# A change to a kernel

A Trainium2 kernel in raw Bass. Each change is traced through the code before it is run; then its result is given, and at the end why.

## The inputs

The reference program's inputs, by name, type and shape:

~~~text
L0_attn_a_x: float32 [4, 1024, 256]
L0_attn_a_w_qkv: float32 [256, 768]
L0_attn_a_w_out: float32 [256, 256]
L0_attn_a_ln_scale: float32 [16]
L0_attn_a_ln_bias: float32 [16]
L0_attn_b_delta: float32 [256, 16, 1]
L0_attn_b_alpha: float32 [256, 16, 1]
L0_attn_b_beta: float32 [256, 16, 1]
L0_attn_b_gamma: float32 [256, 16]
L0_ffn_gate_w: float32 [16, 256]
L0_ffn_w1: float32 [16, 352, 256]
L0_ffn_w2: float32 [16, 256, 176]
L0_ffn_shared_w1: float32 [704, 256]
L0_ffn_shared_w2: float32 [256, 352]
~~~

## The kernel

This version passes the check below. Parts that the changes do not touch are left out, as marked.

~~~python
from contextlib import ExitStack
import numpy as np
import concourse.bass as bass
from concourse import mybir
F32 = mybir.dt.float32
F32R = mybir.dt.float32r
BF16 = mybir.dt.bfloat16
ACT = mybir.ActivationFunctionType
ALU = mybir.AluOpType
AX = mybir.AxisListType
P = 128
B, N, E = 4, 1024, 256
H, D = 16, 16
KE = E // P
NT = N // P
# ... lines 16 to 23 left out
NX, TOPK, IH, SH = 16, 6, 176, 352
# ... lines 25 to 34 left out
def attention(nc, x, w_qkv, w_out, ln_affine, rope, ident_in, x1):
    ctx = ExitStack()
    with ctx:
        def sb(name, shape, dt=F32):
            return ctx.enter_context(nc.sbuf_tensor(name, shape, dt))
        def sem(name):
            return ctx.enter_context(nc.semaphore(name))
        psum = ctx.enter_context(nc.psum_tensor("attn_psum", [P, 8, 512], F32))
# ... lines 43 to 121 left out
        S = lambda n: psum[:, 2 * (n % 2):2 * (n % 2) + 2, :]
# ... lines 123 to 133 left out
        ITEMS = 2 * QUAD
        TOTAL = NU * ITEMS
        def item(n):
# ... lines 137 to 145 left out
        def turns(unit):
            b, odd = unit // 2, unit % 2
            at = {}
            if unit < NU - 1:
                early = 0 if unit < 0 else 4 if unit == 0 else 12
# ... lines 151 to 164 left out
        ORDER = sorted(((unit, *k) for unit in range(-1, NU + 1) for k in turns(unit)),
                       key=lambda k: ITEMS * k[0] + turns(k[0])[k[1:]])
# ... lines 167 to 175 left out
        FIRST, END = -ITEMS - 4, TOTAL + 30
# ... lines 177 to 179 left out
        def _(sp):
# ... lines 181 to 200 left out
            def place(w, j):
# ... lines 202 to 207 left out
                for part, rows in enumerate(((high, high, low), (high, low, high))[j]):
                    for c in range(4):
                        for half in range(2):
                            sp.dma_start(to[64 * half + D * part:64 * half + D * part + D, w % 2, c, :].bitcast(F32),
                                         rows[64 * half + D * c:64 * half + D * c + D, :]).then_inc(s_qk, 16)
# ... lines 213 to 236 left out
        def _(pool):
# ... lines 238 to 242 left out
            def token_rstd(b, g):
# ... lines 244 to 246 left out
                pool.tensor_tensor(r, mv[:, G * g:G * g + G, 1], eps[:], ALU.add).then_inc(s_eps, 1)
                pool.wait_ge(s_eps, n + 1)
                pool.tensor_tensor(r, r, neg_half[:, 0:G], ALU.pow).then_inc(s_rstd, 1)
            def causal(n):
# ... lines 251 to 253 left out
                if pool_squares(n):
                    pool.wait_ge(s_q1, n + 1)
                    pool.tensor_tensor(d, d, d, ALU.mult).then_inc(s_ad1, 1)
# ... lines 257 to 272 left out
        def _(act):
# ... lines 274 to 278 left out
            for k in range(KE):
                for half in range(2):
                    to, of = qk_columns(wq_h, k, half)
                    act.activation(to, of, ACT.Copy).then_inc(s_wh, 1)
            act.activation(wq_h[:, :, 2 * E:], wq_f[:, :, 2 * E:], ACT.Copy).then_inc(s_wh, 1)
            def square(n):
# ... lines 285 to 288 left out
                act.activation(a[:, n % RA, :, 0:width(u)], S(n)[:, :, 0:width(u)], ACT.Square).then_inc(s_q1, 1)
# ... lines 290 to 293 left out
            def keep_output(m):
# ... lines 295 to 297 left out
                act.activation(ot[:], OT(m % 2), ACT.Copy).then_inc(s_ot, 1)
            def high_rows(unit, i):
                act.wait_ge(s_t, TURN[unit, "XT", i] + 1)
                act.activation(xh[:, i // 2, i % 2, :], T(TURN[unit, "XT", i]), ACT.Copy).then_inc(s_xh, 1)
            def high_out(unit, i):
                act.wait_ge(s_t, TURN[unit, "AO", i] + 1)
                act.activation(at_h[:, i % 2, :], T(TURN[unit, "AO", i]), ACT.Copy).then_inc(s_aT, 1)
# ... lines 305 to 318 left out
            def values_in(unit, i):
# ... lines 320 to 323 left out
                act.activation(to, T(n).rearrange("p (h d) -> p h d", d=D), ACT.Copy).then_inc(s_ta, 1)
            for n in range(FIRST, END):
# ... lines 326 to 330 left out
                for unit, kind, i in turns_at(n):
# ... lines 332 to 335 left out
                    if kind == "C":
                        if unit < 0 and i == 0:
                            act.wait_ge(s_const, 16 * 10)
                            act.activation(wo_h[:], wo_f, ACT.Copy).then_inc(s_wh, 1)
# ... lines 340 to 352 left out
        def _(dve):
# ... lines 354 to 363 left out
            def normalise(b, i):
                if i % G == 0:
                    dve.wait_ge(s_rstd, NG * b + i // G + 1)
                dve.tensor_scalar(xa[:, i, :], xa[:, i, :], mv[:, i, 0:1], rstd[:, i:i + 1],
                                  ALU.subtract, ALU.mult).then_inc(s_xn, 1)
            def square(n):
# ... lines 370 to 373 left out
                dve.tensor_tensor(t, t, t, ALU.mult).then_inc(s_a, 1)
            def norm(m):
# ... lines 376 to 385 left out
                dve.tensor_tensor(to, o[:, :, :, 0:D], r.unsqueeze(3).to_broadcast([P, G, Q, D]),
                                  ALU.mult).then_inc(s_nrm, 1)
# ... lines 388 to 395 left out
            def rotate(unit, c):
# ... lines 397 to 405 left out
                dve.tensor_tensor(t[:, 1, :], bank, sines[:, GT * g:GT * g + GT], ALU.mult).then_inc(s_td, 1)
# ... lines 407 to 409 left out
            def standard(unit, c):
                n = TURN[unit, "R", c]
                dve.wait_ge(s_t, n + 1)
                dve.tensor_tensor(cs[:, c, :], cs[:, c, :], T(n), ALU.mult).then_inc(s_td, 1)
            def low(unit, c):
                dve.wait_ge(s_hi, 4 * (unit + 1) + c + 1)
                dve.scalar_tensor_tensor(out=cs[:, c, :].bitcast(F32R), in0=cs[:, c, :], scalar=affine[:, 1:2],
                                         in1=sq[:, c, :], op0=ALU.add, op1=ALU.subtract).then_inc(s_lo, 1)
            def residual(unit, y):
# ... lines 419 to 422 left out
                dve.tensor_tensor(t, t, T(TURN[unit, "Y", y]).rearrange("p (t e) -> p t e", e=E), ALU.add).then_inc(s_td, 1)
# ... lines 424 to 475 left out
        def _(pe):
# ... lines 477 to 498 left out
            def project(unit, c):
                w, j, g = unit + 1, c // 2, c % 2
                n = TURN[unit, "P", c]
                rows = 2 * (w // 2) - 2 if w >= 2 else -1
                pe.wait_ge(s_td, N_TD[TURN[rows, "XT", 3] + 1])
# ... lines 504 to 626 left out
                        variance(unit)
NEVER = (-2.0 ** 98, -2.0 ** 99, -2.0 ** 100)
def ffn_schedule(groups, blocks, gate_first, put_off):
    TT = 2 * NT
# ... lines 631 to 637 stand in the diff
    roots, units, gathers, done, pos, landed = [], [], [], {}, {}, {}
    left = [("R", g, i) for g in range(len(groups)) for i in range(blocks[g])]
    close_at, shared_at, last_r = {}, {}, {}
    soon, norms = [], []
    late = [("S", q, 0, 0) for q in put_off]
    pool_t, dve_t, t, n, split, running = float(FIRST), float(FIRST), float(FIRST), FIRST, 0, None
# ... lines 644 to 649 left out
    def add(ready, rank, *job):
        jobs.append((ready, rank, len(jobs) + len(pos), job))
    def allowed(job):
        kind = job[0]
        if kind == "stat":
            return sum(k[0] == "norm" and pos[k] < n for k in pos) > len(order) - 4
        if kind == "places":
            return job[1] == 0 or ("weights", job[1] - 1) in pos
        return True
    def free(q):
        held = [p for p in (*range(4), *range(NT, q + NT)) if p % 5 == (q + NT) % 5][-1:]
        return all(landed.get(group[p], 1e9) <= t for p in held)
# ... lines 662 to 666 left out
    def finished(job):
        pos[job] = n
        kind, *key = job
        if kind == "stat":
            roots.append((dve_t, job))
        elif kind == "norm" and key[0] == 0:
            if key[1] + 3 < NT:
                add(t + 4, 0, "stat", 0, key[1] + 3)
        elif kind == "norm" and key[0] == 1:
            add(t + 2, 2, "lag", key[1])
        elif kind == "lag":
            at_act.setdefault(n + 1, []).append(("silu", key[0]))
            add(t + 2.5, 2, "conv", key[0])
        elif kind == "conv":
            add(t, 2, "stat", 2, key[0])
        elif kind == "choose":
            g = group[key[0]]
            if key[0] == groups[g][-1]:
                at_pe.setdefault(n + 1, []).append(("ranks", g))
                add(t + 2, 1, "places", g)
        elif kind == "places":
            g = key[0]
            units.extend((dve_t + 0.5, "scatter", q, b) for q in groups[g] for b in range(B))
            at_pe.setdefault(n + 1, []).append(("experts", g))
            add(t + 2, 1, "table", g)
            add(t, 1, "shift", g)
        elif kind == "shift":
            at_act.setdefault(n + 1, []).append(("exp", key[0]))
# ... lines 695 to 709 stand in the diff
    sums_at = {}
    waiting = []
    while True:
        item = None
        if n >= 0:
            q = len(start)
            if items and items[-1][0] == "S" and items[-1][2:] != (B - 1, 1):
                _, q0, b0, h0 = items[-1]
                item = ("S", q0, b0, 1) if h0 == 0 else ("S", q0, b0 + 1, 0)
            elif items and items[-1][0] == "L" and items[-1][2] != B - 1:
                item = ("L", items[-1][1], items[-1][2] + 1)
            elif q < TT and pos.get(("norm", 0, q) if q < NT else ("norm", 2, q - NT), 1e9) + 4 <= n:
                start[q] = n
                item = ("L", q, 0) if q in gate_first else ("S", q, 0, 0)
                if q in gate_first and q not in put_off:
                    soon.append(("S", q, 0, 0))
            elif soon:
                item = soon.pop(0)
            elif left and landed.get(left[0][1], 1e9) + 3 <= t:
                item = left.pop(0)
                if not left or left[0][1] != item[1]:
                    last_r[item[1]] = n
            elif not left and len(start) == TT and late:
                item = late.pop(0)
        if n >= 0 and item is None and (left or len(start) < TT):
            t += 0.25
        else:
            if item is not None:
                if item[0] == "S" and item[3] == 0 and item[1] not in gate_first or item[0] == "L":
# ... lines 739 to 744 stand in the diff
            for q in [q for q in close_at if close_at[q] + 1 == n and (q % 1 == 0) and (items[close_at[q]][2] == B - 1)]:
                add(t, 1, "choose", q)
                del close_at[q]
            if norms and norms[0][0] <= t and (norms[0][1][1] != 1 or free(norms[0][1][2])) and not at_act.get(n):
                job = norms.pop(0)[1]
                at_act[n], at_act[n + 1] = [(*job, 0)], [(*job, 1)]
                n += 1
                finished(job)
                n -= 1
# ... lines 754 to 760 stand in the diff
                if running is None:
                    for r in [r for r in waiting if r[0] <= dve_t][:1]:
                        q, b = r[1:]
                        if b == 0 and q not in sums_at:
# ... lines 765 to 771 stand in the diff
                    able = [j for j in jobs if j[0] <= dve_t and allowed(j[3])]
                    if not able:
                        break
                    pick = min(able, key=urgency)
                    jobs.remove(pick)
                    running = [pick[3], 0]
                    if pick[3][0] == "stat":
                        order.append(pick[3])
                job, i = running
                at_dve.setdefault(n, []).append((*job, i))
                dve_t += parts(job)[i]
                running[1] += 1
                if running[1] == len(parts(job)):
                    running = None
                    finished(job)
            for q in range(TT):
# ... lines 788 to 794 stand in the diff
            t += (0.25 if item and item[0] == "L" else 1.0) + extra
            n += 1
        while pool_t <= t:
            if roots and roots[0][0] <= pool_t:
                _, job = roots.pop(0)
                pool.append(("root", *job[1:]))
                pool_t += 1.5
                norms.append((pool_t + 0.7, ("norm", *job[1:])))
                continue
            if units and units[0][0] <= pool_t:
                _, what, q, b = units.pop(0)
                pool.append((what, q, b))
# ... lines 807 to 810 left out
            ok = gathers and gathers[0][0] <= pool_t and all(landed.get(g, 1e9) <= pool_t for g in alias)
            if ok:
                _, what, q, b = gathers[0]
                j = B * q + b - 4
                ok = j < 0 or pos.get(("rows", j // B, j % B), 1e9) < n
            if ok:
                gathers.pop(0)
                pool.append((what, q, b))
                pool_t += 3.5
                waiting.append((pool_t + 1.7, q, b))
                continue
            pool_t += 0.1
    return items, start, at_dve, at_act, at_pe, pool, {k[1:]: i for i, k in enumerate(order)}, pos, sums_at, FIRST, n + 6
def feed_forward(nc, x1, w1, w2, gate, taps_in, ident_in, weights_t, x3, out):
    ctx = ExitStack()
    with ctx:
        def sb(name, shape, dt=F32):
            return ctx.enter_context(nc.sbuf_tensor(name, shape, dt))
        def sem(name):
            return ctx.enter_context(nc.semaphore(name))
        psum = ctx.enter_context(nc.psum_tensor("ffn_psum", [P, 8, 512], F32))
        U32, I32 = mybir.dt.uint32, mybir.dt.int32
        xs = SLOTS
        ys = [nc.dram_tensor(f"ys{i}", (BLOCKS_MAX * P, E), F32, kind="Internal").ap() for i in range(3)]
        shared = nc.dram_tensor("ysh", (2, B, NT, P, E), F32, kind="Internal").ap()
        TT = 2 * NT
        GROUPS = [range(0, 3), range(3, 6), range(6, 8), range(8, 11), range(11, 14), range(14, 16)]
# ... lines 838 to 844 stand in the diff
        is_r = lambda n: items[n][0] == "R"
        full = lambda n: items[n][0] != "L"
        own_x = lambda n: items[n][0] != "S" or items[n][3] == 0
        closes = lambda n: is_r(n) or items[n][0] == "S" and items[n][3] == 1
        late = lambda n: items[n][0] == "S" and items[n][1] in PUT_OFF
        gates = lambda n: items[n][0] == "L" or items[n][0] == "S" and items[n][3] == 0 and items[n][1] not in GATE_FIRST
        TIX, OIX, RIX, FIX, LIX = ([sum(f(i) for i in range(n)) for n in range(NI + 1)]
# ... lines 852 to 857 left out
        LAST = {g: max(n for n in range(NI) if items[n][:2] == ("R", g)) for g in range(len(GROUPS))}
        S_LAST = {q: items.index(("S", q, B - 1, 1)) for q in range(TT)}
        by_time = lambda table: {n: [k for k in table if table[k] == n] for n in set(table.values())}
# ... lines 861 to 864 left out
        before = sb("before", [P, P], F32R)
        ones = sb("ones", [P, P], F32R)
        taps = sb("taps_sb", [P, LAGS, E])
        rows = sb("rows", [P, 24, E])
        xn5 = sb("xn5", [P, 5, B, E])
        acc = sb("acc", [P, 3, B, E])
        ysh = sb("ysh_sb", [P, 2, B, E])
# ... lines 872 to 874 left out
        sg = sb("sg", [P, 2, IH])
        ac = sb("ac", [P, 2, 240])
        ah = sb("ah", [P, 2, E], F32R)
        al = sb("al", [P, 2, E], F32R)
# ... lines 879 to 881 left out
        rstd = sb("f_rstd", [P, 4, B])
        bias = sb("f_bias", [P, 4, B])
        zero = sb("f_zero", [P, B])
        eps = sb("f_eps", [P, B])
        neg_half = sb("f_half", [P, B])
        pad = sb("f_pad", [P, 1])
        warm = sb("warm", [P, 1])
        rest = sb("rest", [P, B, NX + 2])
        top = sb("top", [P, B, 8])
        MB = 3 * B
        lg = sb("lg", [P, 2, MB, NX + 2])
        mx = sb("mx", [P, MB])
        mask = sb("mask", [P, 2, MB, NX], F32R)
# ... lines 895 to 898 left out
        wt = sb("wt", [P, 3, MB, TOPK])
# ... lines 900 to 907 left out
        lag = sb("lag", [P, 3, E])
        pick = lag[:].rearrange("p i e -> p (i e)")[:, 0:B * TOPK * NX].rearrange("p (b k e) -> p b k e", b=B, k=TOPK)
        scratch = acc[:, 2].rearrange("p b e -> p (b e)")
# ... lines 911 to 913 left out
        diag = rows[:, 20:24].rearrange("p b e -> p (b e)")
        xn = lambda q: rows[:, 4 * (q - 4):4 * (q - 4) + 4] if 4 <= q < NT else xn5[:, q % 5]
        stage = lambda i: ysh[:, i % 4 // 2, 2 * (i % 2):2 * (i % 2) + 2]
        rowset = lambda q, b: rows[:, 6 * ((B * q + b) % 4):6 * ((B * q + b) % 4) + 6]
        local = lambda q, b: B * (q - GROUPS[GROUP[q]][0]) + b
# ... lines 919 to 926 left out
        AT = lambda n: psum[:, 4 + n % 2, 0:E]
        Y = lambda m: psum[:, 6 + m % 2, 0:E]
        RANK = lambda nb: psum[:, 3, 0:nb * NX]
# ... lines 930 to 936 stand in the diff
        s_w1 = sem("f_w1")
        s_acc = [sem(f"f_acc{i}") for i in range(3)]
        s_ysh = [sem(f"f_ysh{i}") for i in range(2)]
# ... lines 940 to 945 left out
        def stored(engine, n):
            for i in range(NY):
                engine.wait_ge(s_ys[i], 16 * len(range(i, OIX[n + 1], NY)))
# ... lines 949 to 953 left out
        EXPERTS = [NX, NX + 1, *range(NX)]
        LOADS = [sum(1 for r in ((0, P), (P, IH), (P, IH)) for _ in pieces(e * IH + r[0], e * IH + r[1])) for e in EXPERTS]
        LANDED = [16 * sum(LOADS[i % 4:i + 1:4]) for i in range(len(EXPERTS))]
        W1_LOADS = [sum(1 for _ in pieces(e * IH, e * IH + IH)) for e in EXPERTS]
        block = ctx.enter_context(nc.Block())
        @block.sync
        def _(sp):
            tile_rows = lambda dram, q: dram[:, q % NT, :, :].rearrange("b p e -> p b e")
            def load_rows(q):
                if q >= 3:
                    sp.wait_ge(s["xn"], q - 2)
                sp.dma_start(acc[:, q % 3], tile_rows(x1, q)).then_inc(s_acc[q % 3], 16)
# ... lines 966 to 996 left out
            def block_out(n):
                m = OIX[n]
                sp.wait_ge(s["y"], m + 1)
                if is_r(n):
                    _, g, i = items[n]
                    if i == 0 and g >= 3:
                        sp.wait_ge(s["sum1"], B * (GROUPS[g - 3][-1] + 1))
                    to = ys[g % 3][i * P:i * P + P, :]
                else:
                    _, q, b, _ = items[n]
                    to = shared[q // NT, b, q % NT]
                sp.dma_start(to, yo[:, m % NY]).then_inc(s_ys[m % NY], 16)
            def summands(q):
                use = NT + q
                before_ = q - 3
                if before_ < 0:
                    sp.wait_ge(s["xn"], use - 2)
                else:
                    if before_ < NT:
                        sp.wait_ge(s["xn"], NT + before_ + 1)
                    sp.wait_ge(s_out[use % 3], 16 * (before_ // 3 + 1))
# ... lines 1018 to 1020 left out
                sp.dma_start(acc[:, use % 3], tile_rows(x3 if q >= NT else x1, q)).then_inc(s_acc[use % 3], 16)
                if q in PUT_OFF:
                    return
                stored(sp, S_LAST[q])
                if 2 <= q < NT + 2:
                    sp.wait_ge(s["sum3"], q - 1)
                sp.wait_ge(s["wl"], 2 * len(EXPERTS))
                if q >= 2:
                    sp.wait_ge(s["sum1"], B * (q - 1))
                sp.dma_start(ysh[:, q % 2], tile_rows(shared[q // NT], q)).then_inc(s_ysh[q % 2], 16)
# ... lines 1031 to 1036 stand in the diff
            load_rows(0)
            sp.dma_start(ident[:], ident_in).then_inc(s["const"], 16)
            sp.dma_start(taps_raw, taps_in).then_inc(s["taps_in"], 16)
            for k in range(KE):
# ... lines 1041 to 1045 left out
            for i in range(2):
                down_rows(i)
            sp.wait_ge(s["taps_d"], 1)
            sp.wait_ge(s["taps_a"], 3)
# ... lines 1050 to 1059 stand in the diff
                for q in LOADS_AT.get(n, ()):
                    load_rows(q)
                if 0 <= n + 4 < NI and is_r(n + 4):
                    block_rows(n + 4)
                if 0 <= n - 5 < NI and closes(n - 5) and not late(n - 5):
                    block_out(n - 5)
                for q in OUTS.get(n, ()):
                    rows_out(q)
                for q in SUMS.get(n, ()):
                    summands(q)
            for i in range(3):
                sp.wait_ge(s_out[i], 16 * len([q for q in range(TT) if (NT + q) % 3 == i]))
        @block.gpsimd
        def _(pool):
# ... lines 1074 to 1077 left out
            for i, lo in enumerate((0, 64)):
                pool.wait_ge(s["made"], 4 + i)
                pool.memset(ysh[lo:lo + 16].rearrange("p a b e -> p (a b e)"), 0.0).then_inc(s["made"], 1)
            pool.wait_ge(s["made"], 6)
            pool.memset(warm[:], 0.0).then_inc(s["made"], 1)
# ... lines 1083 to 1088 left out
            pool.memset(zero[:], 0.0).then_inc(s["zero"], 1)
            pool.wait_ge(s["zero"], 1)
            def root(which, q):
                k = ROOT[which, q]
                pool.wait_ge(s["stat"], k + 1)
                r, minus = rstd[:, k % 4], bias[:, k % 4]
                pool.tensor_tensor(r, mv[:, k % 4, :, 1], eps[:], ALU.add).then_inc(s["eps"], 1)
                pool.tensor_tensor(minus, zero[:], mv[:, k % 4, :, 0], ALU.subtract).then_inc(s["minus"], 1)
# ... lines 1097 to 1099 left out
                pool.wait_ge(s["minus"], k + 1)
                pool.tensor_tensor(minus, minus, r, ALU.mult).then_inc(s["root"], 1)
# ... lines 1102 to 1111 left out
            def gather(q, b):
# ... lines 1113 to 1118 left out
                if j >= 4:
                    pool.wait_ge(s["sum1"], j - 3)
# ... lines 1121 to 1124 left out
            for what, i, j in POOL:
                if what == "root":
                    root(i, j)
                elif what == "scatter":
# ... lines 1129 to 1132 left out
        def _(act):
            def high(n):
# ... lines 1135 to 1138 left out
                act.activation(xt[:, i % 3], XT, ACT.Copy).then_inc(s["x"], 1)
            def silu(n):
# ... lines 1141 to 1144 left out
                act.activation(sg[:, f % 2], GU(n)[:, 0:IH], ACT.Silu).then_inc(s["sg"], 1)
            def high_act(n):
# ... lines 1147 to 1149 left out
                    act.wait_ge(s["d"], f - 1)
                act.activation(ah[:, f % 2], AT(f), ACT.Copy).then_inc(s["ah"], 1)
            def output(n):
                m = OIX[n]
# ... lines 1154 to 1160 stand in the diff
                    act.wait_ge(s_ys[m % NY], 16 * (m // NY))
                act.activation(yo[:, m % NY], Y(m), ACT.Copy).then_inc(s["y"], 1)
            def exp(g):
                act.wait_ge(s["sm"], g + 1)
                t = lg[:, g % 2, 0:B * len(GROUPS[g]), 0:NX]
                act.activation(t, t, ACT.Exp).then_inc(s["ex"], 1)
                act.activation(warm[:], warm[:], ACT.Silu)
            def conv_silu(q):
                act.wait_ge(s["conv"], q + 1)
                z = ysh[:, q % 2]
                act.activation(z, z, ACT.Silu).then_inc(s["silu"], 1)
            def norm(which, q, part):
                k, of = ROOT[which, q], acc[:, (q if which == 0 else NT + q) % 3]
                to = xn(q if which == 0 else NT + q)
                if part == 0:
                    act.wait_ge(s["root"], k + 1)
                    if which == 1:
                        for p in [p for p in (*range(4), *range(NT, q + NT)) if p % 5 == (q + NT) % 5][-1:]:
                            act.wait_ge(s_sc[GROUP[p]], SCATTERED[GROUP[p]])
                for b in (2 * part, 2 * part + 1):
                    last = act.activation(to[:, b], of[:, b], ACT.Identity, scale=rstd[:, k % 4, b:b + 1], bias=bias[:, k % 4, b:b + 1])
                    last.then_inc(s["norm"], 1)
                if part and which != 1:
                    act.wait_ge(s["norm"], B * k + B)
                    act.activation(warm[:], warm[:], ACT.Copy).then_inc(s["xn"], 1)
            def split(i):
                act.wait_ge(s_stage[i % 4], LANDED[i])
                to = w2_of(EXPERTS[i])
                act.activation(to[:, 0:E], stage(i)[:, 0], ACT.Copy).then_inc(s["wh"], 1)
                act.activation(to[:, 2 * E:3 * E], stage(i)[:, 1], ACT.Copy).then_inc(s["wh"], 1)
            act.wait_ge(s["taps_in"], 16)
            act.activation(tw[:, 0:2], tw[:, 0:2], ACT.Sigmoid).then_inc(s["taps_a"], 1)
            act.wait_ge(s["made"], 11)
            act.activation(before[:], tri, ACT.Copy).then_inc(s["taps_a"], 1)
            act.activation(ones[:], tri, ACT.Identity, scale=0.0, bias=1.0).then_inc(s["taps_a"], 1)
            for r in range(2):
                act.wait_ge(s["taps_p"], r + 1)
                act.activation(taps[:, 2 * r:2 * r + 2], psum[:, r, :].rearrange("p (m e) -> p m e", e=E), ACT.Copy).then_inc(s["taps_a"], 1)
            act.activation(warm[:], warm[:], ACT.Silu)
            done = 0
            for n in range(FIRST, END):
                if 0 <= n < NI and full(n):
# ... lines 1203 to 1209 stand in the diff
                    output(n - 3)
                if 0 <= n - 1 < NI and full(n - 1):
                    high_act(n - 1)
                for what, *key in at_act.get(n, ()):
                    if what == "exp":
                        exp(*key)
                    elif what == "norm":
                        norm(*key)
                    else:
                        conv_silu(*key)
        @block.vector
        def _(dve):
            links = [0]
            def link(ins):
                links[0] += 1
                ins.then_inc(s["link"], 1)
                dve.wait_ge(s["link"], links[0])
            def link_apart(ins):
                link(ins)
                dve.memset(pad[:], 0.0)
            def tap_columns():
                sd, sa, be, ga = (tw[:, i] for i in range(4))
                dve.wait_ge(s["taps_a"], 1)
                link(dve.tensor_tensor(sa, sd, sa, ALU.mult))
                link(dve.tensor_tensor(be, be, ga, ALU.mult))
                link(dve.tensor_tensor(be, be, sa, ALU.mult))
                link(dve.tensor_scalar(be, be, float(1.0 / 16) ** 0.5, None, ALU.mult))
                link(dve.tensor_scalar(sa, sa, -1.0, 1.0, ALU.mult, ALU.add))
# ... lines 1238 to 1246 left out
            def split(i):
                to = w2_of(EXPERTS[i])
                dve.wait_ge(s["wh"], 2 * i + 2)
                dve.tensor_tensor(to[:, E:2 * E], stage(i)[:, 0], to[:, 0:E].bitcast(F32), ALU.subtract).then_inc(s["wl"], 1)
                rem = to[64:P, 2 * E:3 * E]
                dve.tensor_tensor(rem, stage(i)[64:P, 1], rem.bitcast(F32), ALU.subtract).then_inc(s["wl"], 1)
            def summed(which, q):
                return acc[:, (q if which == 0 else NT + q) % 3]
            def stat(which, q, part):
                k, of = ROOT[which, q], summed(which, q)
                if part == 0:
                    if k >= 4:
                        dve.wait_ge(s["norm"], B * (k - 3))
                    if which == 0:
                        dve.wait_ge(s_acc[q % 3], 16 * (q // 3 + 1))
                    else:
                        dve.wait_ge(s["sum1" if which == 1 else "sum3"], B * q + B if which == 1 else q + 1)
# ... lines 1264 to 1272 left out
            def product(n):
                dve.wait_ge(s["g"], n + 1)
                u = GU(n)
                if full(n):
                    dve.wait_ge(s["sg"], FIX[n] + 1)
                if gates(n):
                    q, b = items[n][1:3]
                    dve.tensor_copy(lg[:, GROUP[q] % 2, local(q, b), 0:NX], u[:, WE:WE + NX]).then_inc(s["lgc"], 1)
                if full(n):
# ... lines 1282 to 1286 left out
                    dve.tensor_tensor(to[:, 0:IH], t, u[:, IH:2 * IH], ALU.mult).then_inc(s["m"], 1)
            def low_act(n):
                f = FIX[n]
                dve.wait_ge(s["ah"], f + 1)
                dve.tensor_tensor(al[:, f % 2], AT(f), ah[:, f % 2].bitcast(F32), ALU.subtract).then_inc(s["al"], 1)
# ... lines 1292 to 1307 left out
            def places(g, part):
# ... lines 1309 to 1331 left out
                else:
# ... lines 1333 to 1335 left out
                    dve.tensor_scalar(idx[:, g % 3, 0:nb], slots[:, 0:nb], -1.0, None, ALU.add).then_inc(s["idx"], 1)
            def shift(g, part):
                nb = B * len(GROUPS[g])
                t = lg[:, g % 2, 0:nb, 0:NX]
                link(dve.reduce_max(mx[:, 0:nb], t, AX.X))
                dve.tensor_tensor(t, t, mx[:, 0:nb].unsqueeze(2).to_broadcast([P, nb, NX]), ALU.subtract).then_inc(s["sm"], 1)
            def weights(g, part):
                nb = B * len(GROUPS[g])
                if part == 0:
                    t, m = lg[:, g % 2, 0:nb, 0:NX], mx[:, 0:nb]
                    dve.wait_ge(s["ex"], g + 1)
                    link(dve.reduce_sum(m, t, AX.X))
                    link(dve.reciprocal(m, m))
                    link(dve.tensor_tensor(comb[:, 0:nb], t, m.unsqueeze(2).to_broadcast([P, nb, NX]), ALU.mult))
                    link(dve.tensor_tensor(comb[:, 0:nb], comb[:, 0:nb], mask[:, g % 2, 0:nb].bitcast(F32), ALU.mult))
                    return
                lo = (part - 1) // 2 * B
                shape = [P, B, TOPK, NX]
                if part % 2:
                    link(dve.tensor_tensor(pick, slot[:, lo:lo + B].unsqueeze(2).to_broadcast(shape),
                                           slots[:, lo:lo + B, 0:TOPK].unsqueeze(3).to_broadcast(shape), ALU.is_equal))
                    link(dve.tensor_tensor(pick, pick, comb[:, lo:lo + B].unsqueeze(2).to_broadcast(shape), ALU.mult))
                else:
                    link(dve.reduce_sum(wt[:, g % 3, lo:lo + B], pick, AX.X))
            def table_out(g, part):
                dve.wait_ge(s["tb"], g + 1)
                if g >= 3:
                    dve.wait_ge(s["g"], LAST[g - 3] + 1)
# ... lines 1364 to 1386 stand in the diff
                if part == 0:
                    dve.wait_ge(s["norm"], B * ROOT[1, q] + B)
                    dve.wait_ge(s["taps_a"], 5)
                    link(dve.tensor_tensor(z, y, over(0, B), ALU.mult))
                elif part == 1:
                    link(dve.tensor_tensor(lag[:], y[:, 0:3], over(1, 3), ALU.mult))
                elif part == 2:
                    link(dve.tensor_tensor(z[:, 1:], z[:, 1:], lag[:], ALU.add))
                else:
                    m, count = (2, 2) if part == 3 else (3, 1)
                    t = lag[:, 0:count]
                    link(dve.tensor_tensor(t, y[:, 0:count], over(m, count), ALU.mult))
                    last = dve.tensor_tensor(z[:, m:], z[:, m:], t, ALU.add)
                    if part == 3:
                        link(last)
                    else:
                        last.then_inc(s["conv"], 1)
            def add_convolution(q, part):
                dve.wait_ge(s["silu"], q + 1)
                t = acc[:, (NT + q) % 3]
                dve.tensor_tensor(t, t, ysh[:, q % 2], ALU.add).then_inc(s["sum3"], 1)
            tap_columns()
            done = 0
            for n in range(FIRST, END):
                if 0 <= n - 2 < NI and full(n - 2):
# ... lines 1412 to 1418 stand in the diff
                    if what == "stat":
                        stat(*key)
                    elif what == "choose":
                        choose(*key)
                    elif what == "places":
                        places(*key)
                    elif what == "table":
                        table_out(*key)
                    elif what == "shift":
                        shift(*key)
                    elif what == "weights":
                        weights(*key)
                    elif what == "rows":
# ... lines 1432 to 1437 stand in the diff
        def _(pe):
            def taps_to_all():
                pe.wait_ge(s["taps_d"], 1)
# ... lines 1441 to 1447 left out
            def transpose_rows(n):
# ... lines 1449 to 1455 left out
                else:
                    q, b = items[n][1:3]
                    pe.wait_ge(s["xn"], q + 1)
                    of = xn(q)[:, b]
# ... lines 1460 to 1493 left out
            def transpose_act(n):
                f = FIX[n]
                pe.wait_ge(s["m"], f + 1)
                if f >= 2:
                    pe.wait_ge(s["al"], f - 1)
# ... lines 1499 to 1501 left out
            def down(n):
                m, f = OIX[n], FIX[n]
                pe.wait_ge(s["al"], f + 1)
# ... lines 1505 to 1509 left out
                if is_r(n) and RIX[n] == 0:
                    pe.wait_ge(s["wl"], 2 * len(EXPERTS))
# ... lines 1512 to 1616 left out
~~~

## The check

Each version is built for the chip and then run in the instruction-level simulator with its race detector on. The run must end, and the outputs must be finite and agree with the reference within bounds. A version can fail by a data race, a semaphore race, a deadlock, NaN or inf, wrong values, a read of memory that it has not written, or a refusal by the build. The simulator fills memory that was never written with NaN and refuses most reads of bytes that still belong to an earlier tile.

## Change 1, to the kernel above

~~~diff
--- before.py
+++ after.py
@@ -631,7 +631,7 @@
     group = {q: g for g, tiles in enumerate(groups) for q in tiles}
     alias = {group[q] for q in range(4, NT)}
     COST = {"stat": (0.4, 0.45, 0.3), "choose": (0.4, 0.55), "table": (0.05,), "shift": (0.3,),
-            "rows": (0.45, 0.45, 0.45, 0.2), "lag": (0.55, 0.45, 0.45, 0.6, 0.4), "conv": (0.55,)}
+            "rows": (0.45, 0.45, 0.45, 0.2), "lag": (0.55, 0.45, 0.45, 0.6, 0.4), "conv": (0.55,), "more": (0.55,)}
     FIRST, SPLITS = -10, NX + 2
     items, start, at_dve, at_act, at_pe, pool, order = [], {}, {}, {}, {}, [], []
     jobs = [(FIRST + 1.0 + q, 0, q, ("stat", 0, q)) for q in range(3)]
@@ -695,15 +695,18 @@
             add(t + 3, 1, "weights", key[0])
         elif kind == "rows" and key[1] == B - 1 and key[0] < NT:
             add(t, 2, "stat", 1, key[0])
+        if kind == "rows" and key[1] == B - 1 and key[0] in put_off:
+            add(max(t, shared_at.get(key[0], 1e9) + 5), 2, "more", key[0])
     def sums_from(q):
         before = q - 3
         need = [pos.get(("norm", 0, NT + q - 3), 1e9)] if before < 0 else []
         if before >= 0:
-            need.append(pos.get(("norm", 2, before), 1e9) if before < NT else pos.get(("rows", before, B - 1), 1e9) + 3)
+            need.append(pos.get(("norm", 2, before), 1e9) if before < NT else
+                        pos.get(("more", before) if before in put_off else ("rows", before, B - 1), 1e9) + 5)
         if q >= 2:
             need.append(pos.get(("conv", q - 2) if q - 2 < NT else ("rows", q - 2, B - 1), 1e9))
         if q >= NT:
-            need.append(pos.get(("conv", q - NT), 1e9) + 3)
+            need.append(pos.get(("conv", q - NT), 1e9) + 5)
         if q not in put_off:
             need.append(shared_at.get(q, 1e9) + 7)
         return max(need) + 1
@@ -739,6 +742,8 @@
                     close_at[item[1]] = n
                 if item[0] == "S" and item[2:] == (B - 1, 1):
                     shared_at[item[1]] = n
+                    if ("rows", item[1], B - 1) in pos and item[1] in put_off:
+                        jobs[:] = [(t + 5 if j[3] == ("more", item[1]) else j[0], *j[1:]) for j in jobs]
                 items.append(item)
             for g in [g for g in last_r if last_r[g] + 6 == n]:
                 gathers.extend((t, "gather", q, b) for q in groups[g] for b in range(B))
@@ -754,7 +759,7 @@
             dve_t = max(dve_t, t + 0.4)
             if item is not None and item[0] != "L":
                 dve_t += 0.44 + (0.08 if item[0] == "S" and item[3] == 0 else 0)
-            if split < SPLITS and (n in (FIRST + 2, FIRST + 3) or n > 0 and n % 2 == 0):
+            if split < SPLITS and (n in (FIRST + 2, FIRST + 3) or n > 0 and n % 4 == 2):
                 dve_t += 0.38
                 split += 1
             while dve_t < t + 1.8:
@@ -765,7 +770,7 @@
                             if sums_from(q) > n:
                                 break
                             sums_at[q] = max(sums_from(q), FIRST)
-                        if b == 0 and n < sums_at[q] + 4 or q in put_off and shared_at.get(q, 1e9) + 3 > n:
+                        if b == 0 and n < sums_at[q] + 4:
                             break
                         waiting.remove(r)
                         add(dve_t, 3, "rows", q, b)
@@ -788,7 +793,7 @@
                 if q not in sums_at and sums_from(q) <= n:
                     sums_at[q] = n
             if not (left or late or soon or norms or jobs or roots or units or gathers or waiting or running) and len(start) == TT \
-                    and ("rows", TT - 1, B - 1) in pos:
+                    and ("more", TT - 1) in pos:
                 break
             extra = 0.7 if any(w[0] == "ranks" for w in at_pe.get(n, ())) else 0.0
             t = max(t, dve_t - 2.45)
@@ -838,7 +843,7 @@
         GROUP = {q: g for g, tiles in enumerate(GROUPS) for q in tiles}
         NBK = [(TOPK * B * P * len(tiles) + NX * (P - 1)) // P for tiles in GROUPS]
         WE = 2 * IH
-        PUT_OFF = (TT - 2, TT - 1)
+        PUT_OFF = range(TT - 4, TT)
         GATE_FIRST = (*GROUPS[0], *PUT_OFF)
         items, START, at_dve, at_act, at_pe, POOL, ROOT, POS, SUMS_AT, FIRST, END = ffn_schedule(GROUPS, NBK, GATE_FIRST, PUT_OFF)
         NI = len(items)
@@ -930,7 +935,7 @@
         COUNT = psum[:, 3, E:E + NX]
         EXPERT = psum[0:1, 3, 2 * E - P:2 * E]
         names = """const made wh wl taps_in taps_a taps_v taps_d taps_p stat eps root xn lgc sm ex mask rank idx tb tab
-                   t x g sg m a ah al d y link sum1 lags conv silu sum3 zero minus norm""".split()
+                   t x g sg m a ah al d y link sum1 lags conv silu sum3 more zero minus norm""".split()
         s = {n: sem("f_" + n) for n in names}
         s_stage = [sem(f"f_stage{i}") for i in range(4)]
         s_ws = sem("f_ws")
@@ -1031,6 +1036,8 @@
             def rows_out(q):
                 if q < NT:
                     sp.wait_ge(s["sum3"], q + 1)
+                elif q in PUT_OFF:
+                    sp.wait_ge(s["more"], q + 1 - PUT_OFF[0])
                 else:
                     sp.wait_ge(s["sum1"], B * q + B)
                 sp.dma_start(tile_rows(x3 if q < NT else out, q), acc[:, (NT + q) % 3]).then_inc(s_out[(NT + q) % 3], 16)
@@ -1050,10 +1057,10 @@
             load_rows(2)
             early = 2
             SUMS = by_time(SUMS_AT)
-            OUTS = by_time({q: POS["conv", q] + 1 if q < NT else POS["rows", q, B - 1] + 1 for q in range(TT)})
+            OUTS = by_time({q: POS["conv", q] + 3 if q < NT else POS[("more", q) if q in PUT_OFF else ("rows", q, B - 1)] + 3 for q in range(TT)})
             LOADS_AT = by_time({q: POS["norm", 0, q - 3] + 1 for q in range(3, NT)})
             for n in range(FIRST, END):
-                for i in ([early] if n % 2 and early < len(EXPERTS) else []):
+                for i in ([early] if n % 4 == 1 and early < len(EXPERTS) else []):
                     gate_up_rows(i)
                     down_rows(i)
                     early += 1
@@ -1154,7 +1161,10 @@
                 act.wait_ge(s["d"], FIX[n] + 1)
                 if late(n):
                     _, q, b, _ = items[n]
-                    act.wait_ge(s["sum1"], B * (q - 1))
+                    if q - 2 in PUT_OFF:
+                        act.wait_ge(s["more"], q - 1 - PUT_OFF[0])
+                    else:
+                        act.wait_ge(s["sum1"], B * (q - 1))
                     act.activation(ysh[:, q % 2, b], Y(m), ACT.Copy).then_inc(s["y"], 1)
                     return
                 if m >= NY:
@@ -1203,7 +1213,7 @@
                     silu(n)
                 if 0 <= n + 2 < NI and own_x(n + 2):
                     high(n + 2)
-                if n in (FIRST + 1, FIRST + 2) or (n > 0 and n % 2 and done < len(EXPERTS)):
+                if n in (FIRST + 1, FIRST + 2) or (n > 0 and n % 4 == 1 and done < len(EXPERTS)):
                     split(done)
                     done += 1
                 if 0 <= n - 3 < NI and closes(n - 3):
@@ -1364,23 +1374,28 @@
                 dve.tensor_copy(table[:, g % 3], EXPERT).then_inc(s["tab"], 1)
             def add_rows(q, b, part):
                 g, j, use = GROUP[q], B * q + b, NT + q
-                sums = acc[:, use % 3, b], ysh[:, q % 2, b]
+                sums = acc[:, use % 3, b], rowset(q, b)[:, 1] if q in PUT_OFF else ysh[:, q % 2, b]
                 if part == 0:
                     if b == 0:
                         dve.wait_ge(s_acc[use % 3], 16 * (use // 3 + 1))
-                    if q in PUT_OFF:
-                        dve.wait_ge(s["y"], OIX[items.index(("S", q, b, 1))] + 1)
-                    elif b == 0:
+                    if b == 0 and q not in PUT_OFF:
                         dve.wait_ge(s_ysh[q % 2], 16 * (q // 2 + 1))
                     dve.wait_ge(s_rows[j % 4], 16 * TOPK * (j // 4 + 1))
                 if part == 3:
                     dve.tensor_tensor(sums[0], sums[0], sums[1], ALU.add).then_inc(s["sum1"], 1)
                     return
                 for k in (2 * part, 2 * part + 1):
-                    t = sums[k % 2]
-                    last = dve.scalar_tensor_tensor(out=t, in0=rowset(q, b)[:, k], scalar=wt[:, g % 3, local(q, b), k:k + 1],
-                                                    in1=t, op0=ALU.mult, op1=ALU.add)
+                    t, row, weight = sums[k % 2], rowset(q, b)[:, k], wt[:, g % 3, local(q, b), k:k + 1]
+                    if k == 1 and q in PUT_OFF:
+                        last = dve.tensor_scalar(t, row, weight, None, ALU.mult)
+                    else:
+                        last = dve.scalar_tensor_tensor(out=t, in0=row, scalar=weight, in1=t, op0=ALU.mult, op1=ALU.add)
                 link(last)
+            def add_shared(q, part):
+                dve.wait_ge(s["y"], OIX[items.index(("S", q, B - 1, 1))] + 1)
+                dve.wait_ge(s["sum1"], B * q + B)
+                t = acc[:, (NT + q) % 3]
+                dve.tensor_tensor(t, t, ysh[:, q % 2], ALU.add).then_inc(s["more"], 1)
             def lag_sum(q, part):
                 y, z = xn(q + NT), ysh[:, q % 2]
                 over = lambda m, count: taps[:, m].unsqueeze(1).to_broadcast([P, count, E])
@@ -1412,7 +1427,7 @@
                     low_act(n - 2)
                 if 0 <= n < NI:
                     product(n)
-                if n in (FIRST + 2, FIRST + 3) or (n > 0 and n % 2 == 0 and done < len(EXPERTS)):
+                if n in (FIRST + 2, FIRST + 3) or (n > 0 and n % 4 == 2 and done < len(EXPERTS)):
                     split(done)
                     done += 1
                 for what, *key in at_dve.get(n, ()):
@@ -1432,6 +1447,8 @@
                         add_rows(*key)
                     elif what == "lag":
                         lag_sum(*key)
+                    elif what == "more":
+                        add_shared(*key)
                     else:
                         add_convolution(*key)
         @block.tensor
~~~

### Trace

1. The hunks in order.
 - COST gains "more" (0.55).
 - `finished` adds a "more" job after the last rows of a put-off q, and the `sums_from` margins grow to 5.
 - Placing the last S item of q re-times its pending "more" job.
 - The scheduler's split cost moves from `n % 2 == 0` to `n % 4 == 2`.
 - The shared-output condition on rows of put-off q goes, and the loop ends on ("more", 15).
 - PUT_OFF becomes 12..15 (NT = 8, TT = 16).
 - Semaphore `more` is added.
 - `rows_out` waits on it for put-off q, and OUTS moves to +3.
 - SP's early weight loads move from odd n to `n % 4 == 1`.
 - Act's late output waits on `more` for q = 14, 15.
 - Act's `split` moves to `n % 4 == 1`.
 - `add_rows` accumulates odd terms in `rowset[:,1]`, and `add_shared` is new.
 - DVE's `split` moves to `n % 4 == 2`, and the dispatch gains "more".

2. `add_rows` for put-off q. At k=1, `tensor_scalar(t, row, weight, None, ALU.mult)` scales rowset row 1 in place; k=3 and k=5 add onto it, and part 3 folds it into acc. The bytes were written by the gather, awaited by `s_rows[j % 4]`. The slot's next gather is guarded by `pool.wait_ge(s["sum1"], j - 3)`, and sum1 is raised by part 3, the last reader. The operands are SBUF fp32 with a [P,1] scalar, which is a legal form for VectorE.

3. ysh for late outputs. Is ysh[:,0] free when q=12 writes it? The wait is sum1 >= 4*11 = 44, which means rows of q=10 are finished, and they were its last reader. For q=13 the wait is 48, for q=11. For q=14 it is more >= 1 (q=12 finished), and for q=15 more >= 2. `add_shared` waits for `y` of the last S item of q and for sum1 >= B*q+B before reading. Both counters are raised in order by one engine each. The reuse is ordered.

4. acc. `rows_out(12)` waits for more >= 1. `summands(15)` waits for s_out of q=12. In the schedule `need` for q=15 holds more(12)+5, and OUTS is more+3, so SP issues the output first. xn5 slots of 12..15 are 2, 3, 4, 0, and no later tile takes them, so postponing S(12) and S(13) keeps their rows.

5. Could "more" be emitted too early on DVE? For q=14, S(14,3,1) falls 24 items after the last R. By the schedule's costs, its rows finish about one or two items before that, so the job takes the `t + 5` path. The margin is thin, but no failure is shown.

6. Split pace. SP starts the loop with `early = 2`; there are len(EXPERTS) = 18 experts. FIRST = -10. The old odd n gave -9, -7, ..., so the 16 remaining loads were issued by n = 21. The new `n % 4 == 1` gives -7, -3, 1, 5, ..., and expert 17 is issued at n = 53. Act's split 17 comes at n = 61 and DVE's at n = 62. Early trips: split 2 at Act n=1 needs the load at SP n=-7, and split 4 at n=9 needs the load at n=1. These agree.

7. Which waits demand all the splits? PE's `down` for the first R waits for wl >= 36. R items come only when `soon` is empty, after 12 L, 24 soon S, and the S items of q=3..7 whose norms arrive in time. That is about 76 items, past n = 62, so this one does not block.

8. The other wait is on SP itself, in `summands`: `sp.wait_ge(s["wl"], 2 * len(EXPERTS))`, i.e. 36, reached for every q that is not put off. SP is one queue: if it meets this before n = 53, the remaining loads stand behind it. When is SUMS_AT[0]? It needs `shared_at(0) + 7`, the pos of norm(0,5), and then +1.

9. The schedule by hand. Before n=0, t equals n.
 - Stat 0 ends at dve_t = -7.45, the root runs about -7.4 to -5.9, and the norm is ready at -5.2, so it is placed at n=-5 with pos -4.
 - Norm 1 gets pos -2 and norm 2 pos 0.
 - L items of q=0, 1, 2 then fill n = 0..11 at 0.25 of t each, so t is about 3 at n=12. DVE work there does not push t, since dve_t - 2.45 stays below it.
 - Stat(0,3) becomes ready at t = -1 and ends at about 0.55. Its root ends at about 2.1 and its norm is ready at about 2.8, so norm(0,3) is placed at n=12 with pos 13.
 - At n=12, q=3 is not eligible: it needs pos + 4 <= n. The next branch takes `soon.pop(0)` = S(0). Its 8 items take n = 12..19, so shared_at[0] = 19.

10. So sums_from(0) = max(norm(0,5), 19+7) + 1. Stat 5 runs about n=20..21 and its norm lands around n=26 to 27, so the value, and what `sums_at[q] = n` records, is about 27. Is that figure sensitive? For S(0) to be late enough, norm(0,3) would need pos <= 8, while t is only 2 at n=8 and the norm is ready at 2.8. Some scheduler lines (urgency, parts) are left out, but the shift needed is large: sums_at[0] would have to reach 53.

11. SP at n=27. Loads issued by then are at -7, -3, 1, ..., 25: nine of them, experts 2..10. `summands(0)` issues the acc load, then waits for wl >= 36. Experts 11..17 are never loaded, because their `gate_up_rows`/`down_rows` follow on the same SP queue. If Act gets that far, its `split(11)` waits on `s_stage[3]` for bytes never issued, and DVE's split waits for `wh`; wl stops at 22. The cycle closes: SP waits for wl, wl for Act's split, and Act for SP. In the old pace all loads were issued at n=21, before 27, so SP could wait while DVE reached its last split at n=32.

12. Weighing. The ysh, acc and rowset changes are ordered by waits. The slower pace of SP's loads puts seven of them behind a wait that depends on them, on every execution order. The forecast is a hang, with the thin timing of "more" for q=14 (step 5) a distant second.

Verdict before the run: it deadlocks (chance of passing: 12 in 100).

### Result

The version deadlocked.

~~~text
DeadlockException: Deadlock detected!
simulate(): machine quiescent with 20 timeline(s) still parked — deadlock:
  Core 0: SP waits for DVE, DVE waits for ACT, ACT waits for SP.
  Core 0: SP is stuck at I-7748 (DMACopy, kernel.py:1035): f_wl (Sem141) is 22 and must
~~~

## Trying a fix

Step 11 found this. Line 1035 is the `ysh` DMA in `summands`, held by its wait for `wl` 36; `f_wl` is 22, so eleven splits ran, experts 0..10. The cut message names the same SP, DVE, ACT cycle. The schedule must place summands after DVE's last split, n = 62.

~~~diff
--- before.py
+++ after.py
@@ -709,5 +709,5 @@
             need.append(pos.get(("conv", q - NT), 1e9) + 5)
         if q not in put_off:
-            need.append(shared_at.get(q, 1e9) + 7)
+            need.append(max(shared_at.get(q, 1e9) + 7, 4 * SPLITS - 8))
         return max(need) + 1
     sums_at = {}
~~~

With SPLITS = 18, no ordinary summands precede n = 65. SP has issued expert 17 at n = 53, and the splits at 61 and 62 need nothing behind the wait. Rows of q = 0 need 87 R blocks first, so they come later anyway. The slow pace and `ysh` guard stay. The remaining risk is a fault the hang hid, above all the placing of `more` for q = 14 or an early load wait in left-out lines. Chance of passing: 73 in 100.

The patched version failed with a data race.

~~~text
RaceCondition: Single-core race (core 0)
READ(warm) without proper synchronization with prior op WRITE(warm) which is Activation instruction #720, but this READ is only synchronized with Activation instructions through #719.
Prior Instruction I-13050 : ACT Activation wait:S[f_norm]>=32 out=[dt.float32@warm_set:[[1, 128], [1, 1]]] in=[dt.float32@warm_set:[[1, 128], [1, 1]], 0, 1, 0] func=ActivationFunctionType.Copy  update:S[f_xn]++1
Current Instruction I-13065 : ACT Activation out=[dt.float32@warm_set:[[1, 128], [1, 1]]] in=[dt.float32@warm_set:[[1, 128], [1, 1]], 0, 1, 0] func=ActivationFunctionType.Silu 
Prior Instruction Traceback:
  File 
~~~

### A second try, on top of the first

The first fault is gone: SP is no longer parked, and a race the hang likely hid now shows. `f_norm` >= 32 is B*k+B with k = 7, so I-13050 is `norm`'s `warm` Copy that raises `xn`. I-13065, the Silu on `warm` in `exp`, reads what it wrote. Act's own wait covers only through #719, the last normalising activation; the Copy is #720. Nothing Act waits for between them counts the Copy. Spacing from another engine's wait had ordered them; the changed split pace and costs likely moved `exp` next to this `norm`. The repair tried here orders Act's earlier `warm` writes before every Silu in `exp`. The Exp just before it raises `ex` and follows the Copy in Act's program, so waiting for `ex` suits any placement. `norm` already waits this way before its own Copy.

~~~diff
--- before.py
+++ after.py
@@ -1175,4 +1175,5 @@
                 t = lg[:, g % 2, 0:B * len(GROUPS[g]), 0:NX]
                 act.activation(t, t, ACT.Exp).then_inc(s["ex"], 1)
+                act.wait_ge(s["ex"], g + 1)
                 act.activation(warm[:], warm[:], ACT.Silu)
             def conv_silu(q):
~~~

The wait needs only Act's own Exp, so it cannot close a cycle. The detector counts Act instructions in order, so knowing the Exp covers #720 and every earlier `warm` access. The next `ex` increment follows the wait in Act's program, so no semaphore race arises. The risk is a later fault still hidden: another access ordered only by former spacing, or `more` for q = 14 placed too early. Chance of passing: 72 in 100.

The patched version passed the check.

The run confirms both repairs together; the patched version was not run on a chip. The wait for `ex` adds real order. The first hunk ran alone and raced; the second was not run without the first. The first try asked for a place after DVE's last split, which is stricter than the cause: what the splits wait for from SP has to be issued before SP's wait, the last load at n = 53 included. Its numbers 0..10 and 17 are places in the list `EXPERTS`, whose first two entries are `NX` and `NX + 1`, not expert numbers. That the hang hid it, that earlier waits had ordered the two accesses and that the split pace moved `exp` stay guesses, since they rest on left-out scheduler lines.

## Why change 1 failed

A wait that needs every load consumed must come, on the queue that issues those loads, after the last of them and after whatever else the consumers need from that queue. The rule follows from the code and from the first message. Before the change, odd trips put expert 17 at n = 21, ahead of the first shared load; nothing in `sums_from` asked for that order.

The second rule is that program order on one engine does not make a write visible to that engine's next read; a wait has to count the writer or a later compute instruction of the same in-order engine, directly or through another engine's signal, or an explicit drain has to stand between the two. The Trainium skill's VectorE page gives the measured case on trn2, a ScalarE accumulator output read stale as the next operation's scale included. Here `Exp` stands between the Copy and the Silu, and `warm` carries no result that a printed line uses, so neither a stale read on a chip nor a wrong output from it is shown.

The chip was not run, but the first cycle is an unsatisfiable semaphore wait, which the Trainium skill's hang page lists as a cause of hangs, so a chip would hang too.

The trace in hindsight. The forecast was right. Steps 6, 8 and 11 decided it. If Act stopped for want of load 11, SP stopped between n = 25 and n = 28, which brackets the 27 of step 10; the message does not show which of SP's signals Act lacked, and `NY`, which sets its other wait on SP (`s_ys`), is not printed. Steps 9 and 10 rest partly on left-out scheduler lines (`urgency`, `parts`), and step 7's count of about 76 items on estimated norm arrivals. The trace did not look at `warm`, on which the first try then raced. The code behind the thin "more" margin for q = 14 in step 5 is unchanged in the patched version and passed the simulator there, under a schedule with later `sums_at`.

To carry over. When a change slows the rate at which one queue issues loads, find every later wait on that same queue that needs all of those loads consumed, and compare the trip of the last load with the earliest trip at which the schedule places that wait. When it also moves jobs, check that each same-engine reuse of a scratch tile still follows a wait that covers the earlier access.
